# A change to a kernel

A Trainium2 kernel in Tile for eight cores. Each change is traced through the code before it is run; then its result is given, and at the end why.

## The inputs

From the reference program:

~~~python
kernel_name = 'mk_audio_tower_d1_tok_aud1d768_r4_49bbab'
~~~

The reference program's inputs, by name, type and shape, before any split over the cores:

~~~text
x: bfloat16 [8, 80000]
L0_tok_mel_filters: bfloat16 [40, 51]
L0_tok_dct: bfloat16 [13, 40]
L0_tok_w_proj: bfloat16 [13, 192]
L0_tok_b_proj: bfloat16 [192]
L0_attn_W_qkv: bfloat16 [192, 576]
L0_attn_b_qkv: bfloat16 [576]
L0_attn_W_gate: bfloat16 [192, 192]
L0_attn_b_gate: bfloat16 [192]
L0_attn_W_proj: bfloat16 [192, 192]
L0_attn_b_proj: bfloat16 [192]
L0_attn_ln_g: bfloat16 [192]
L0_attn_ln_b: bfloat16 [192]
L0_ffn_w_router: bfloat16 [8, 192]
L0_ffn_expert_bias: bfloat16 [8]
L0_ffn_Wg: bfloat16 [8, 384, 192]
L0_ffn_Wu: bfloat16 [8, 384, 192]
L0_ffn_Wd: bfloat16 [8, 192, 384]
L0_ffn_sg: bfloat16 [384, 192]
L0_ffn_su: bfloat16 [384, 192]
L0_ffn_sd: bfloat16 [192, 384]
~~~

## The kernel

This version passes the check below. Lines that stand in the diff are not repeated here, as marked.

~~~python
import numpy as np
from concourse import mybir, bass
F32 = mybir.dt.float32
BF16 = mybir.dt.bfloat16
I32 = mybir.dt.int32
ACT = mybir.ActivationFunctionType
ALU = mybir.AluOpType
AX = mybir.AxisListType
T = 500
TP = 512
# ... lines 11 to 17 stand in the diff
    win = 0.54 - 0.46 * np.cos(2.0 * np.pi * n / 99.0)
    k = np.arange(51)
    ang = 2.0 * np.pi * np.outer(n, k) / 100.0
    c = np.zeros((128, NCONST), np.float64)
    c[:100, 0:51] = np.cos(ang) * win[:, None]
    c[:100, 51:102] = -np.sin(ang) * win[:, None]
    c[:, 102:230] = np.eye(128)
    c[:, 230:358] = (np.arange(128)[None, :] >= np.arange(128)[:, None])
    bm = np.zeros((96, 6, 17))
    for h in range(6):
        bm[h * 16:(h + 1) * 16, h, :] = 1.0
# ... lines 29 to 48 stand in the diff
    out = outs[0]
    cb, cf = _consts()
# ... lines 51 to 79 stand in the diff
            nc.gpsimd.dma_start(out=lT[:, :, 41], in_=ins["L0_attn_ln_b"][:].rearrange("(k p) -> p k", p=96))
        wqkv = cp.tile([96, 2, 576], BF16, name="wqkv")
# ... lines 82 to 99 stand in the diff
        wua = cp.tile([128, 8 * 576], BF16, name="wua")
        wda = cp.tile([96, 8 * 768], BF16, name="wda")
        for hf in range(2):
            e0 = hf * 4
            nc.sync.dma_start(out=wga[:, e0 * 576:(e0 + 4) * 576].rearrange("p (e f) -> p e f", e=4),
                              in_=ins["L0_ffn_Wg"][e0:e0 + 4, :, :].rearrange("e (p o) d -> p e (o d)", p=128))
            nc.sync.dma_start(out=wua[:, e0 * 576:(e0 + 4) * 576].rearrange("p (e f) -> p e f", e=4),
                              in_=ins["L0_ffn_Wu"][e0:e0 + 4, :, :].rearrange("e (p o) d -> p e (o d)", p=128))
            for k in range(2):
                nc.sync.dma_start(
                    out=wda[:, e0 * 768:(e0 + 4) * 768].rearrange("p (e k f) -> p e k f", e=4, k=2)[:, :, k, :],
                    in_=ins["L0_ffn_Wd"][e0:e0 + 4, k * 96:(k + 1) * 96, :].rearrange("e p f -> p e f"))
        ident = cst[:, 102:230]
# ... lines 113 to 162 stand in the diff
        st = cp.tile([128, 16], F32, name="st")
        nc.vector.reduce_sum(st[:41, 0:1], Mu[:41, :], axis=AX.X)
# ... lines 165 to 236 stand in the diff
                for k in range(2):
                    for fo in range(3):
# ... lines 239 to 311 stand in the diff
            nc.vector.reciprocal(den[:W, :], den[:W, :])
            at = wp.tile([128, 12, 16], BF16, name="at")
            nc.vector.tensor_tensor(at[:W, :, :], nv[:, :, 0:16], den[:W, :, None].broadcast_to([W, 12, 16]), op=ALU.mult)
# ... lines 315 to 326 stand in the diff
                for k in range(2):
                    nc.tensor.matmul(o, lhsT=win(attnT[:, k, :], hf, jj), rhs=wpr[:, k, :], start=False, stop=False, skip_group_check=True)
            fP.append(P_)
            bs = wp.tile([W, 2, 6], F32, name="bs")
            mv = wp.tile([W, 2, 2], F32, name="mv")
            for jj in range(2):
                nc.vector.bn_stats(bs[:, jj, :], P_[:W, jj * 192:(jj + 1) * 192])
            for jj in range(2):
                nc.vector.bn_aggr(mv[:, jj, :], bs[:, jj, :])
            ve = wp.tile([W, 2], F32, name="ve")
            nc.vector.tensor_scalar(ve[:], mv[:, :, 1], 1e-5, None, op0=ALU.add)
            rs = wp.tile([W, 2], F32, name="rs")
            nc.gpsimd.tensor_tensor(rs[:], ve[:], cfs[:W, 5:7], op=ALU.pow)
            xt = wp.tile([W, 2, 192], BF16, name="xt")
            for jj in range(2):
                nc.vector.tensor_scalar(xt[:, jj, :], P_[:W, jj * 192:(jj + 1) * 192], mv[:, jj, 0:1], rs[:, jj:jj + 1],
                                        op0=ALU.subtract, op1=ALU.mult)
            xP = bank(BF16)
            for k in range(2):
                for jj in range(2):
                    nc.tensor.transpose(xP[:96, k * 256 + jj * 128:k * 256 + jj * 128 + W], xt[:, jj, k * 96:(k + 1) * 96], ident[:W, :W])
# ... lines 348 to 353 stand in the diff
                    nc.tensor.matmul(lgP[:W, jj * 8:jj * 8 + 8], lhsT=x_[:, k, jj, :], rhs=wrT[:, k, :], start=(k == 0), stop=(k == 1))
            lg = lgP[:W, :16].rearrange("p (j e) -> p j e", j=2)
            nmx = wp.tile([W, 2], F32, name="nmx")
            nc.vector.tensor_reduce(nmx[:], lg, axis=AX.X, op=ALU.max, negate=True)
            ex = wp.tile([W, 2, 8], F32, name="ex")
            sm = wp.tile([W, 2], F32, name="sm")
            sel = wp.tile([W, 2, 8], F32, name="sel")
            top = wp.tile([W, 2, 8], F32, name="top")
            cm = wp.tile([W, 2, 8], F32, name="cm")
            sc = wp.tile([W, 2], F32, name="sc")
            for jj in range(2):
                nc.scalar.activation(ex[:, jj, :], lg[:, jj, :], ACT.Exp, bias=nmx[:, jj:jj + 1], accum_out=sm[:, jj:jj + 1])
            for jj in range(2):
                nc.vector.scalar_tensor_tensor(sel[:, jj, :], ebias[:W, :], sm[:, jj:jj + 1], ex[:, jj, :], op0=ALU.mult, op1=ALU.add)
# ... lines 368 to 417 stand in the diff
                                     start=(fo == 0), stop=(fo == 2))
# ... lines 419 to 433 stand in the diff
                (recv,) = cc.sems
                cc.remote_dma_broadcast_einops(every[hf][:], o16[hf][:].rearrange("p j d -> p (j d)"), remote_sem=recv,
                                               repeat="R p f -> S p R f")
# ... lines 437 to 444 stand in the diff
~~~

## The check

Each version is built for the chip and then run in the instruction-level simulator with its race detector on. The run must end, and the outputs must be finite and agree with the reference within bounds. A version can fail by a data race, a semaphore race, a deadlock, NaN or inf, wrong values, a read of memory that it has not written, or a refusal by the build. The simulator fills memory that was never written with NaN and refuses most reads of bytes that still belong to an earlier tile. Tile gives a tile its slot at its first write; tiles of one tag take their slots in the order in which the code first writes them, while other ready work may be reordered; a deadlock over slots is found when the kernel is built.

## Change 1, to the kernel above

~~~diff
--- before.py
+++ after.py
@@ -11,7 +11,7 @@
 W = 125
 def input_shard_spec():
     return {"x": (("core_a", "core_b", "hbm"), None)}
-NCONST = 640
+NCONST = 1024
 def _consts():
     import ml_dtypes
     n = np.arange(100)
@@ -29,20 +29,23 @@
     c[:96, 358:460] = bm.reshape(96, 102)
     c[:, 462:470] = np.arange(8)[None, :]
     c[:, 470:598] = 1.0
-    c[:, 598 + 41] = 1.0
+    c[0, 598 + 41] = 1.0
+    c[1, 598 + 42] = 1.0
+    c[1, 641:833] = 1.0
     f = np.zeros((128, 8), np.float32)
     f[:, 0] = 1e-6
-    f[[40, 41, 104, 105], 0] = np.e
+    f[[40, 41, 42, 104, 105, 106], 0] = np.e
     f[:64, 1] = (1.0 + 1e-5) / 192
     f[64:, 1] = 1.0 / 192
     f[:64, 2] = 1e-10
     f[64:, 2] = 1e-5
-    f[[41, 105], 1] = 0.0
-    f[[41, 105], 2] = 1.0
+    f[[41, 42, 105, 106], 1] = 0.0
+    f[[41, 42, 105, 106], 2] = 1.0
     par = (np.arange(128) // 16) % 2
     f[:, 3] = par == 0
     f[:, 4] = par == 1
     f[:, 5:7] = -0.5
+    f[:, 7] = -1.0
     return c.astype(ml_dtypes.bfloat16), f
 def kernel(tc, ins, outs):
     nc = tc.nc
@@ -51,29 +54,34 @@
     cdram = nc.inline_tensor(cb, name="kconst")
     fdram = nc.inline_tensor(cf, name="kconstf")
     with tc.sbuf_pool(name="cst", bufs=1) as cp, tc.sbuf_pool(name="wk", bufs=2) as wp, \
-            tc.psum_pool(name="psm", bufs=5) as pm_, tc.psum_pool(name="psf", bufs=2) as pf_, \
-            tc.psum_pool(name="psk", bufs=1) as pk_:
-        def bank(dt=F32, pool=pm_):
-            return pool.tile([128, 512 if dt == F32 else 1024], dt, name="bank")
+            tc.psum_pool(name="psc", bufs=3) as psc, tc.psum_pool(name="psm", bufs=3) as psm, \
+            tc.psum_pool(name="psf", bufs=2) as psf:
+        def bank(dt=F32, pool=None):
+            return (pool or psm).tile([128, 512 if dt == F32 else 1024], dt, name="bank")
         def row(ap):
             return ap.rearrange("(o d) -> o d", o=1)
-        xs = cp.tile([125, 4, 160], BF16, name="xs")
-        nc.sync.dma_start(out=xs[:], in_=ins["x"][:, :].flatten().rearrange("(p j s) -> p j s", p=125, j=4))
+        nc.scalar.preload_act_table_set("natural_log_exp_and_others")
+        xs = cp.tile([125, 4, 100], BF16, name="xs")
+        nc.sync.dma_start(out=xs[:], in_=ins["x"][:, :].flatten().rearrange("(j p s) -> p j s", p=125, j=4)[:, :, 0:100])
         cst = cp.tile([128, NCONST], BF16, name="cst")
         nc.scalar.dma_start(out=cst[:], in_=cdram[:, :])
+        dct = cp.tile([13, 40], BF16, name="dct")
+        nc.sync.dma_start(out=dct[:], in_=ins["L0_tok_dct"][:, :])
+        wpj = cp.tile([13, 192], BF16, name="wpj")
+        nc.scalar.dma_start(out=wpj[:], in_=ins["L0_tok_w_proj"][:, :])
         mel4 = cp.tile([40, 2, 51], BF16, name="mel4")
         nc.sync.dma_start(out=mel4[:], in_=ins["L0_tok_mel_filters"][:, None, :].broadcast_to([40, 2, 51]))
         cfs = cp.tile([128, 8], F32, name="cfs")
         nc.scalar.dma_start(out=cfs[:], in_=fdram[:, :])
-        dct = cp.tile([13, 40], BF16, name="dct")
-        nc.gpsimd.dma_start(out=dct[:], in_=ins["L0_tok_dct"][:, :])
-        wpj = cp.tile([13, 192], BF16, name="wpj")
-        nc.sync.dma_start(out=wpj[:], in_=ins["L0_tok_w_proj"][:, :])
         Mu = cp.tile([42, 192], BF16, name="Mu")
         nc.gpsimd.dma_start(out=Mu[40:41, :], in_=row(ins["L0_tok_b_proj"][:]))
         nc.gpsimd.dma_start(out=Mu[41:42, :], in_=row(ins["L0_attn_b_proj"][:]))
-        brow = cp.tile([1, 768], BF16, name="brow")
-        lT = cp.tile([96, 2, 42], BF16, name="lT")
+        brow = cp.tile([2, 768], BF16, name="brow")
+        lT = cp.tile([96, 2, 43], BF16, name="lT")
+        lG = cp.tile([96, 2, 43], BF16, name="lG")
+        nc.vector.memset(lT[:], 0.0)
+        nc.vector.memset(lG[:], 0.0)
+        nc.vector.memset(brow[:], 0.0)
         gcol = cp.tile([96, 2], BF16, name="gcol")
         with nc.allow_non_contiguous_dma("two short columns"):
             nc.gpsimd.dma_start(out=gcol[:], in_=ins["L0_attn_ln_g"][:].rearrange("(k p) -> p k", p=96))
@@ -82,18 +90,19 @@
         nc.sync.dma_start(out=wqkv[:], in_=ins["L0_attn_W_qkv"][:, :].rearrange("(k p) d -> p k d", p=96))
         wgt = cp.tile([96, 2, 192], BF16, name="wgt")
         nc.sync.dma_start(out=wgt[:], in_=ins["L0_attn_W_gate"][:, :].rearrange("(k p) d -> p k d", p=96))
-        nc.gpsimd.dma_start(out=brow[:, 0:576], in_=row(ins["L0_attn_b_qkv"][:]))
-        nc.gpsimd.dma_start(out=brow[:, 576:768], in_=row(ins["L0_attn_b_gate"][:]))
+        nc.gpsimd.dma_start(out=brow[0:1, 0:576], in_=row(ins["L0_attn_b_qkv"][:]))
+        nc.gpsimd.dma_start(out=brow[0:1, 576:768], in_=row(ins["L0_attn_b_gate"][:]))
+        nc.gpsimd.dma_start(out=brow[1:2, 0:192], in_=cdram[1:2, 641:833])
         sgs = cp.tile([128, 576], BF16, name="sgs")
         nc.sync.dma_start(out=sgs[:], in_=ins["L0_ffn_sg"][:, :].rearrange("(p o) d -> p (o d)", p=128))
         sus = cp.tile([128, 576], BF16, name="sus")
         nc.sync.dma_start(out=sus[:], in_=ins["L0_ffn_su"][:, :].rearrange("(p o) d -> p (o d)", p=128))
         sds = cp.tile([96, 2, 384], BF16, name="sds")
         nc.sync.dma_start(out=sds[:], in_=ins["L0_ffn_sd"][:, :].rearrange("(k p) f -> p k f", p=96))
+        wr = cp.tile([8, 192], BF16, name="wr")
+        nc.sync.dma_start(out=wr[:], in_=ins["L0_ffn_w_router"][:, :])
         wpr = cp.tile([96, 2, 192], BF16, name="wpr")
         nc.sync.dma_start(out=wpr[:], in_=ins["L0_attn_W_proj"][:, :].rearrange("(k p) d -> p k d", p=96))
-        wr = cp.tile([8, 192], BF16, name="wr")
-        nc.sync.dma_start(out=wr[:], in_=ins["L0_ffn_w_router"][:, :])
         ebias = cp.tile([128, 8], BF16, name="ebias")
         nc.sync.dma_start(out=ebias[:], in_=row(ins["L0_ffn_expert_bias"][:]).broadcast_to([128, 8]))
         wga = cp.tile([128, 8 * 576], BF16, name="wga")
@@ -113,50 +122,50 @@
         tri = cst[:, 230:358]
         bmask = cst[:96, 358:460]
         ones = cst[:, 470:598]
-        onehot41 = cst[0:1, 598:640]
+        rowsel = cst[0:2, 598:641]
         melT = cp.tile([102, 128], BF16, name="melT")
         nc.vector.memset(melT[:], 0.0)
-        lG = cp.tile([96, 2, 42], BF16, name="lG")
-        nc.gpsimd.memset(lG[:], 0.0)
         logE = cp.tile([128, TP], BF16, name="logE")
+        L2 = cp.tile([128, TP], BF16, name="L2")
         kf = cp.tile([96, 2, TP], BF16, name="kf")
         qf = cp.tile([96, 2, TP], BF16, name="qf")
         q2 = cp.tile([96, 2, 2, TP], BF16, name="q2")
         attnT = cp.tile([96, 2, TP], BF16, name="attnT")
         nc.gpsimd.memset(logE[:, T:TP], 0.0)
+        nc.gpsimd.memset(L2[:, T:TP], 0.0)
+        vx = cp.tile([128, 4, 12, 17], BF16, name="vx")
+        nc.gpsimd.memset(vx[:, 0:2, :, :], 1.0)
+        nc.gpsimd.memset(kf[:, :, T:TP], 0.0)
+        nc.gpsimd.memset(qf[:, :, T:TP], 0.0)
+        nc.gpsimd.memset(attnT[:, :, T:TP], 0.0)
         for t in range(2):
-            nc.gpsimd.memset(kf[:, t, T:TP], 0.0)
-            nc.gpsimd.memset(qf[:, t, T:TP], 0.0)
-            nc.gpsimd.memset(attnT[:, t, T:TP], 0.0)
-            for par in range(2):
-                nc.gpsimd.memset(q2[:, t, par, T:TP], 0.0)
-        vx = [cp.tile([128, 12, 17], BF16, name=f"vx{c}") for c in range(4)]
-        for c in range(4):
-            nc.gpsimd.memset(vx[c][:], 1.0)
+            nc.gpsimd.memset(q2[:, t, :, T:TP], 0.0)
+        nc.gpsimd.memset(vx[:, 2:4, :, :], 1.0)
         o16 = [cp.tile([128, 2, 192], BF16, name=f"o16{h}") for h in range(2)]
         for h in range(2):
-            nc.gpsimd.memset(o16[h][:], 0.0)
-        dmy = cp.tile([1, 2], F32, name="dmy")
-        nc.vector.memset(dmy[:], 1.0)
-        nc.scalar.activation(dmy[:, 1:2], dmy[:, 0:1], ACT.Ln)
-        pf = bank(BF16)
-        for j in range(4):
-            nc.tensor.transpose(pf[:100, j * 128:j * 128 + 125], xs[:, j, 0:100], ident[:125, :125])
+            nc.gpsimd.memset(o16[h][96:128], 0.0)
+        H = 250
+        def two(ap):
+            return ap.rearrange("p (t q) -> p t q", t=2)
         fr = cp.tile([100, T], BF16, name="fr")
-        pfv = pf[:100, :512].rearrange("s (j p) -> s j p", j=4)[:, :, :125]
-        frv = fr[:, :].rearrange("s (p j) -> s j p", j=4)
-        nc.vector.tensor_copy(frv[:, 0:2, :], pfv[:, 0:2, :])
-        nc.scalar.copy(frv[:, 2:4, :], pfv[:, 2:4, :])
-        pd = bank()
-        nc.tensor.matmul(pd[:102, :T], lhsT=cst[:100, 0:102], rhs=fr[:], start=True, stop=True)
         pw = cp.tile([102, T], BF16, name="pw")
-        nc.scalar.activation(pw[:], pd[:102, :T], ACT.Square)
+        def front_a(h):
+            pf = bank(BF16)
+            for j in range(2):
+                nc.tensor.transpose(pf[:100, j * 128:j * 128 + W], xs[:, 2 * h + j, :], ident[:W, :W])
+            nc.vector.tensor_copy(two(fr[:, h * H:h * H + H]), two(pf[:100, :256])[:, :, :W])
+            pd = bank(pool=psc)
+            nc.tensor.matmul(pd[:102, :H], lhsT=cst[:100, 0:102], rhs=fr[:, h * H:h * H + H], start=True, stop=True)
+            nc.scalar.activation(pw[:, h * H:h * H + H], pd[:102, :H], ACT.Square)
+        def front_b(h):
+            pe = bank(pool=psc)
+            nc.tensor.matmul(pe[:, :H], lhsT=melT[:], rhs=pw[:, h * H:h * H + H], start=True, stop=True)
+            nc.scalar.activation(logE[:, h * H:h * H + H], pe[:, :H], ACT.Ln, bias=cfs[:, 0:1])
+        front_a(0)
+        front_a(1)
         pt = bank(BF16)
         nc.tensor.transpose(pt[:102, :40], mel4[:, :, :].rearrange("p a b -> p (a b)"), ident[:40, :40])
         nc.vector.tensor_copy(melT[:, :].rearrange("p (a c) -> p a c", a=2)[:, :, 0:40], pt[:102, None, :40].broadcast_to([102, 2, 40]))
-        pe = bank()
-        nc.tensor.matmul(pe[:, :T], lhsT=melT[:], rhs=pw[:], start=True, stop=True)
-        nc.scalar.activation(logE[:, :T], pe[:, :T], ACT.Ln, bias=cfs[:, 0:1])
         pm = bank()
         nc.tensor.matmul(pm[:40, :192], lhsT=dct[:], rhs=wpj[:], start=True, stop=True)
         nc.vector.tensor_copy(Mu[:40, :], pm[:40, :192])
@@ -165,72 +174,45 @@
         nc.vector.tensor_scalar(st[:41, 1:2], st[:41, 0:1], 1.0 / 192, None, op0=ALU.mult)
         Mc = cp.tile([41, 192], BF16, name="Mc")
         nc.vector.tensor_scalar(Mc[:], Mu[:41, :], st[:41, 1:2], None, op0=ALU.subtract)
+        front_b(0)
+        front_b(1)
         sq = cp.tile([96, 2, T], BF16, name="sq")
-        for t in range(2):
-            hcP = bank(pool=pf_)
-            nc.tensor.matmul(hcP[:96, :T], lhsT=Mc[:, t * 96:(t + 1) * 96], rhs=logE[:41, :T], start=True, stop=True)
-            nc.scalar.activation(sq[:, t, :], hcP[:96, :T], ACT.Square)
-        varP = bank(pool=pk_)
-        for t in range(2):
-            nc.tensor.matmul(varP[:, :T], lhsT=ones[:96, :], rhs=sq[:, t, :], start=(t == 0), stop=(t == 1))
         SR = cp.tile([128, T], F32, name="SR")
-        nc.scalar.activation(SR[:], varP[:, :T], ACT.Ln, bias=cfs[:, 2:3], scale=cfs[:, 1:2])
-        nc.scalar.activation(SR[:], SR[:], ACT.Exp, scale=-0.5)
-        L2 = cp.tile([128, TP], BF16, name="L2")
-        nc.gpsimd.memset(L2[:, T:TP], 0.0)
-        nc.vector.tensor_tensor(L2[:, :T], logE[:, :T], SR[:], op=ALU.mult)
+        for h in range(2):
+            hs_ = slice(h * H, h * H + H)
+            hcP = bank(pool=psc)
+            for t in range(2):
+                nc.tensor.matmul(hcP[:96, t * 256:t * 256 + H], lhsT=Mc[:, t * 96:(t + 1) * 96], rhs=logE[:41, hs_], start=True, stop=True)
+            nc.scalar.activation(sq[:, :, hs_], two(hcP[:96, :])[:, :, :H], ACT.Square)
+            varP = bank(pool=psc)
+            for t in range(2):
+                nc.tensor.matmul(varP[:, :H], lhsT=ones[:96, :], rhs=sq[:, t, hs_], start=(t == 0), stop=(t == 1))
+            nc.scalar.activation(SR[:, hs_], varP[:, :H], ACT.Ln, bias=cfs[:, 2:3], scale=cfs[:, 1:2])
+            nc.scalar.activation(SR[:, hs_], SR[:, hs_], ACT.Exp, scale=-0.5)
+            nc.vector.tensor_tensor(L2[:, hs_], logE[:, hs_], SR[:, hs_], op=ALU.mult)
         pmt = bank(BF16)
         for k in range(2):
             nc.tensor.transpose(pmt[:96, k * 64:k * 64 + 41], Mc[:, k * 96:(k + 1) * 96], ident[:41, :41])
-        nc.vector.tensor_copy(lG[:, :, 0:41], pmt[:96, :128].rearrange("p (k m) -> p k m", k=2)[:, :, 0:41])
+        nc.vector.tensor_copy(lG[:, :, 0:41], two(pmt[:96, :128])[:, :, 0:41])
         for k in range(2):
             nc.vector.tensor_scalar(lT[:, k, 0:41], lG[:, k, 0:41], gcol[:, k:k + 1], None, op0=ALU.mult)
-        MW = cp.tile([106, 768], BF16, name="MW")
+        MW = cp.tile([107, 768], BF16, name="MW")
+        wC = bank()
+        for k in range(2):
+            nc.tensor.matmul(wC[64:107, :192], lhsT=lG[:, k, :], rhs=wgt[:, k, :], start=(k == 0), stop=False)
+        nc.tensor.matmul(wC[64:107, :192], lhsT=rowsel, rhs=brow[:, 576:768], start=False, stop=True)
+        nc.vector.tensor_copy(MW[64:107, 576:768], wC[64:107, :192])
         wA = bank()
         for k in range(2):
-            nc.tensor.matmul(wA[:42, :384], lhsT=lT[:, k, :], rhs=wqkv[:, k, 0:384], start=(k == 0), stop=False)
-        nc.tensor.matmul(wA[:42, :384], lhsT=onehot41, rhs=brow[:, 0:384], start=False, stop=True)
-        nc.scalar.copy(MW[:42, 0:384], wA[:42, :384])
+            nc.tensor.matmul(wA[:43, :384], lhsT=lT[:, k, :], rhs=wqkv[:, k, 0:384], start=(k == 0), stop=False)
+        nc.tensor.matmul(wA[:43, :384], lhsT=rowsel, rhs=brow[:, 0:384], start=False, stop=True)
+        nc.vector.tensor_copy(MW[:43, 0:384], wA[:43, :384])
         wB = bank()
         for k in range(2):
-            nc.tensor.matmul(wB[:42, :192], lhsT=lT[:, k, :], rhs=wqkv[:, k, 384:576], start=(k == 0), stop=False)
-        nc.tensor.matmul(wB[:42, :192], lhsT=onehot41, rhs=brow[:, 384:576], start=False, stop=True)
-        nc.vector.tensor_copy(MW[:42, 384:576], wB[:42, :192])
-        wC = bank()
-        for k in range(2):
-            nc.tensor.matmul(wC[64:106, :192], lhsT=lG[:, k, :], rhs=wgt[:, k, :], start=(k == 0), stop=False)
-        nc.tensor.matmul(wC[64:106, :192], lhsT=onehot41, rhs=brow[:, 576:768], start=False, stop=True)
-        nc.vector.tensor_copy(MW[64:106, 576:768], wC[64:106, :192])
-        th = cp.tile([96, 2, T], BF16, name="th")
-        for t in range(2):
-            zP = bank()
-            nc.tensor.matmul(zP[:96, :T], lhsT=MW[64:106, 576 + t * 96:576 + (t + 1) * 96], rhs=L2[64:106, :T], start=True, stop=True)
-            nc.scalar.activation(th[:, t, :], zP[:96, :T], ACT.Tanh, scale=0.5)
-        for t in range(2):
-            kP = bank()
-            nc.tensor.matmul(kP[:96, :T], lhsT=MW[:42, 192 + t * 96:192 + (t + 1) * 96], rhs=L2[:42, :T], start=True, stop=True)
-            kk = wp.tile([96, T], BF16, name="kk")
-            nc.vector.scalar_tensor_tensor(kk[:], th[:, t, :], 1.0, kP[:96, :T], op0=ALU.add, op1=ALU.mult)
-            ek = wp.tile([96, T], BF16, name="ek")
-            nc.scalar.activation(ek[:], kk[:], ACT.Exp, scale=0.5)
-            rk = wp.tile([96, T], BF16, name="rk")
-            nc.vector.tensor_scalar(rk[:], kk[:], 0.0, 0.5, op0=ALU.max, op1=ALU.mult)
-            nc.vector.scalar_tensor_tensor(kf[:, t, :T], ek[:], 1.0, rk[:], op0=ALU.min, op1=ALU.add)
-        for t in range(2):
-            qP = bank()
-            nc.tensor.matmul(qP[:96, :T], lhsT=MW[:42, t * 96:(t + 1) * 96], rhs=L2[:42, :T], start=True, stop=True)
-            eq = wp.tile([96, T], BF16, name="eq")
-            nc.scalar.activation(eq[:], qP[:96, :T], ACT.Exp)
-            rq = wp.tile([96, T], BF16, name="rq")
-            nc.scalar.activation(rq[:], qP[:96, :T], ACT.Relu)
-            nc.vector.scalar_tensor_tensor(qf[:, t, :T], eq[:], 1.0, rq[:], op0=ALU.min, op1=ALU.add)
-            for par in range(2):
-                nc.vector.tensor_scalar(q2[:, t, par, :T], qf[:, t, :T], cfs[:96, 3 + par:4 + par], None, op0=ALU.mult)
-        for c in range(4):
-            vP = bank()
-            nc.tensor.matmul(vP[:, :192], lhsT=L2[:42, c * W:c * W + 128], rhs=MW[:42, 384:576], start=True, stop=True)
-            nc.scalar.copy(vx[c][:W, :, 0:16], vP[:W, :192].rearrange("p (h d) -> p h d", h=12))
-        def expert_weights(g_ap, u_ap, d_ap):
+            nc.tensor.matmul(wB[:43, :192], lhsT=lT[:, k, :], rhs=wqkv[:, k, 384:576], start=(k == 0), stop=False)
+        nc.tensor.matmul(wB[:43, :192], lhsT=rowsel, rhs=brow[:, 384:576], start=False, stop=True)
+        nc.vector.tensor_copy(MW[:43, 384:576], wB[:43, :192])
+        def expert_weights(g_ap, u_ap, d_ap, dscale=None):
             res = []
             for nm, ap in (("wgT", g_ap), ("wuT", u_ap)):
                 tp = bank(BF16)
@@ -239,73 +221,108 @@
                         nc.tensor.transpose(tp[:96, (k * 3 + fo) * 128:(k * 3 + fo + 1) * 128], ap(fo, k), ident)
                 w = wp.tile([96, 2, 384], BF16, name=nm, bufs=3)
                 eng = nc.vector.tensor_copy if nm == "wgT" else nc.scalar.copy
-                eng(w[:], tp[:96, :768].rearrange("p (k f) -> p k f", k=2))
+                eng(w[:], two(tp[:96, :768]))
                 res.append(w)
             tp = bank(BF16)
             for fo in range(3):
                 for k in range(2):
                     nc.tensor.transpose(tp[:, fo * 192 + k * 96:fo * 192 + k * 96 + 96], d_ap(k, fo), ident[:96, :96])
             w = wp.tile([128, 3, 192], BF16, name="wdT", bufs=3)
-            nc.vector.tensor_copy(w[:], tp[:, :576].rearrange("p (o d) -> p o d", o=3))
+            src = tp[:, :576].rearrange("p (o d) -> p o d", o=3)
+            if dscale is None:
+                nc.vector.tensor_copy(w[:], src)
+            else:
+                nc.vector.tensor_scalar(w[:], src, dscale, None, op0=ALU.mult)
             res.append(w)
             return res
         wS = expert_weights(lambda fo, k: sgs[:, fo * 192 + k * 96:fo * 192 + k * 96 + 96],
                             lambda fo, k: sus[:, fo * 192 + k * 96:fo * 192 + k * 96 + 96],
-                            lambda k, fo: sds[:, k, :].rearrange("p (f o) -> p f o", o=3)[:, :, fo])
+                            lambda k, fo: sds[:, k, :].rearrange("p (f o) -> p f o", o=3)[:, :, fo], dscale=0.5)
         pr = bank(BF16)
         for k in range(2):
             nc.tensor.transpose(pr[:96, k * 8:k * 8 + 8], wr[:, k * 96:k * 96 + 96], ident[:8, :8])
         wrT = cp.tile([96, 2, 8], BF16, name="wrT")
-        nc.vector.tensor_copy(wrT[:], pr[:96, :16].rearrange("p (k e) -> p k e", k=2))
-        kvP = bank(pool=pk_)
-        S = None
-        for c in range(4):
+        nc.vector.tensor_copy(wrT[:], two(pr[:96, :16]))
+        th = cp.tile([96, 2, T], BF16, name="th")
+        def qkv(h):
+            hs_ = slice(h * H, h * H + H)
+            zP = bank(pool=psc)
+            for t in range(2):
+                nc.tensor.matmul(zP[:96, t * 256:t * 256 + H], lhsT=MW[64:107, 576 + t * 96:576 + (t + 1) * 96], rhs=L2[64:107, hs_], start=True, stop=True)
+            nc.scalar.activation(th[:, :, hs_], two(zP[:96, :])[:, :, :H], ACT.Tanh, scale=0.5)
+            kP = bank(pool=psc)
+            for t in range(2):
+                nc.tensor.matmul(kP[:96, t * 256:t * 256 + H], lhsT=MW[:43, 192 + t * 96:192 + (t + 1) * 96], rhs=L2[:43, hs_], start=True, stop=True)
+            kk = wp.tile([96, 2, H], BF16, name="kk")
+            nc.vector.scalar_tensor_tensor(kk[:], th[:, :, hs_], 1.0, two(kP[:96, :])[:, :, :H], op0=ALU.add, op1=ALU.mult)
+            ek = wp.tile([96, 2, H], BF16, name="ek")
+            nc.scalar.activation(ek[:], kk[:], ACT.Exp, scale=0.5)
+            qP = bank(pool=psc)
+            for t in range(2):
+                nc.tensor.matmul(qP[:96, t * 256:t * 256 + H], lhsT=MW[:43, t * 96:(t + 1) * 96], rhs=L2[:43, hs_], start=True, stop=True)
+            eq = wp.tile([96, 2, H], BF16, name="eq")
+            nc.scalar.activation(eq[:], two(qP[:96, :])[:, :, :H], ACT.Exp, bias=cfs[:96, 7:8])
+            nc.vector.scalar_tensor_tensor(qf[:, :, hs_], eq[:], 1.0, two(qP[:96, :])[:, :, :H], op0=ALU.min, op1=ALU.max)
+            for par in range(2):
+                nc.vector.tensor_scalar(q2[:, :, par, hs_], qf[:, :, hs_], cfs[:96, 3 + par:4 + par], None, op0=ALU.mult)
+            rk = wp.tile([96, 2, H], BF16, name="rk")
+            nc.vector.tensor_scalar(rk[:], kk[:], 0.0, 0.5, op0=ALU.max, op1=ALU.mult)
+            nc.vector.scalar_tensor_tensor(kf[:, :, hs_], ek[:], 1.0, rk[:], op0=ALU.min, op1=ALU.add)
+            vP = bank()
+            for j in range(2):
+                c = 2 * h + j
+                nc.tensor.matmul(vP[:, j * 192:j * 192 + 192], lhsT=L2[:43, c * W:c * W + 128], rhs=MW[:43, 384:576], start=True, stop=True)
+            nc.scalar.copy(vx[:W, 2 * h:2 * h + 2, :, 0:16], vP[:W, :384].rearrange("p (j h d) -> p j h d", j=2, h=12))
+        kvP = bank(pool=psf)
+        A, S = {}, {}
+        def scores(c):
             c0 = c * W
-            A = []
             for r in range(3):
-                sP = bank()
+                sP = bank(pool=psc)
                 for t in range(2):
                     nc.tensor.matmul(sP[:, t * 256:t * 256 + 256].rearrange("p (a q) -> p a q", a=2),
                                      lhsT=kf[32 * r:32 * r + 32, t, c0:c0 + 128],
                                      rhs=q2[32 * r:32 * r + 32, t, :, c0:c0 + 128], start=True, stop=True)
                 a = wp.tile([128, 4, 128], BF16, name=f"A{r}")
                 sv = sP[:, :].rearrange("p (a q) -> p a q", a=4)
-                if r == 0:
+                if r == 2:
                     nc.vector.tensor_tensor(a[:], sv, tri[:, None, :].broadcast_to([128, 4, 128]), op=ALU.mult)
                 else:
                     nc.scalar.copy(a[:], sv)
                     nc.gpsimd.affine_select(a[:], a[:], pattern=[[0, 4], [1, 128]], compare_op=ALU.is_ge,
                                             fill=0.0, base=0, channel_multiplier=-1)
-                A.append(a)
+                A[c, r] = a
+        def state(c):
+            c0 = c * W
+            ktP = bank(BF16)
+            for t in range(2):
+                nc.tensor.transpose(ktP[:W, t * 96:t * 96 + 96], kf[:, t, c0:c0 + W], ident[:96, :96])
+            kt = wp.tile([128, 192], BF16, name="kt")
+            nc.scalar.copy(kt[:W, :], ktP[:W, :192])
+            for t in range(2):
+                nc.tensor.matmul(kvP[:96, t * 102:t * 102 + 102], lhsT=kt[:W, t * 96:t * 96 + 96],
+                                 rhs=vx[:W, c, 6 * t:6 * t + 6, :].rearrange("p h d -> p (h d)"),
+                                 start=(c == 0 and t == 0), stop=(c == 2), skip_group_check=True)
+            S[c] = wp.tile([96, 2, 102], BF16, name="S")
+            nc.vector.tensor_tensor(S[c][:], two(kvP[:96, :204]), bmask[:, None, :].broadcast_to([96, 2, 102]), op=ALU.mult)
+        def av(c):
+            c0 = c * W
             nP = bank()
             first = True
             if c > 0:
                 for t in range(2):
-                    nc.tensor.matmul(nP[:, t * 102:t * 102 + 102], lhsT=qf[:, t, c0:c0 + 128], rhs=S[:, t, :],
+                    nc.tensor.matmul(nP[:, t * 102:t * 102 + 102], lhsT=qf[:, t, c0:c0 + 128], rhs=S[c - 1][:, t, :],
                                      start=first, stop=False, skip_group_check=True)
                     first = False
             n = 0
-            for r in range(3):
+            for r in (2, 0, 1):
                 for t in range(2):
                     for par in range(2):
-                        h = 6 * t + 2 * r + par
+                        hd = 6 * t + 2 * r + par
                         n += 1
-                        nc.tensor.matmul(nP[:, h * 17:h * 17 + 17], lhsT=A[r][:W, 2 * t + par, :], rhs=vx[c][:W, h, :],
+                        nc.tensor.matmul(nP[:, hd * 17:hd * 17 + 17], lhsT=A[c, r][:W, 2 * t + par, :], rhs=vx[:W, c, hd, :],
                                          start=first, stop=(n == 12), skip_group_check=True)
                         first = False
-            if c < 3:
-                ktP = bank(BF16)
-                for t in range(2):
-                    nc.tensor.transpose(ktP[:W, t * 96:t * 96 + 96], kf[:, t, c0:c0 + W], ident[:96, :96])
-                kt = wp.tile([128, 192], BF16, name="kt")
-                nc.scalar.copy(kt[:W, :], ktP[:W, :192])
-                for t in range(2):
-                    nc.tensor.matmul(kvP[:96, t * 102:t * 102 + 102], lhsT=kt[:W, t * 96:t * 96 + 96],
-                                     rhs=vx[c][:W, 6 * t:6 * t + 6, :].rearrange("p h d -> p (h d)"),
-                                     start=(c == 0 and t == 0), stop=(c == 2), skip_group_check=True)
-                S = wp.tile([96, 2, 102], BF16, name="S")
-                nc.vector.tensor_tensor(S[:], kvP[:96, :204].rearrange("p (t f) -> p t f", t=2),
-                                        bmask[:, None, :].broadcast_to([96, 2, 102]), op=ALU.mult)
             nv = nP[:W, :204].rearrange("p (h d) -> p h d", h=12)
             den = wp.tile([128, 12], F32, name="den")
             nc.vector.tensor_scalar(den[:W, :], nv[:, :, 16], 1e-6, None, op0=ALU.add)
@@ -315,12 +332,15 @@
             atP = bank(BF16)
             for t in range(2):
                 nc.tensor.transpose(atP[:96, t * 128:t * 128 + W], at[:W, 6 * t:6 * t + 6, :].rearrange("p h d -> p (h d)"), ident[:W, :W])
-            nc.vector.tensor_copy(attnT[:, :, c0:c0 + W], atP[:96, :256].rearrange("p (t q) -> p t q", t=2)[:, :, :W])
+            nc.scalar.copy(attnT[:, :, c0:c0 + W], two(atP[:96, :256])[:, :, :W])
         def win(ap, hf, jj):
             return ap[:, 250 * hf:250 * hf + 256].rearrange("p (q j) -> p q j", j=2)[:, :, jj]
         fP, xf, cmb, cact = [], [], [], []
-        for hf in range(2):
-            P_ = bank(pool=pf_)
+        key = cp.tile([1, 8], F32, name="key")
+        ks = cp.tile([1, 8], F32, name="ks")
+        eid = cp.tile([1, 8], I32, name="eid")
+        def post(hf):
+            P_ = bank(pool=psf)
             for jj in range(2):
                 o = P_[:, jj * 192:(jj + 1) * 192]
                 nc.tensor.matmul(o, lhsT=win(logE[:42, :], hf, jj), rhs=Mu[:], start=(jj == 0), stop=False, skip_group_check=True)
@@ -348,6 +368,8 @@
             x_ = cp.tile([96, 2, 2, W], BF16, name=f"xf{hf}")
             nc.vector.tensor_copy(x_[:], xP[:96, :512].rearrange("p (k j q) -> p k j q", k=2, j=2)[:, :, :, :W])
             xf.append(x_)
+        def route(hf):
+            x_ = xf[hf]
             lgP = bank()
             for jj in range(2):
                 for k in range(2):
@@ -368,50 +390,56 @@
                 nc.vector.max(top[:, jj, :], sel[:, jj, :])
                 nc.vector.scalar_tensor_tensor(cm[:, jj, :], sel[:, jj, :], top[:, jj, 1:2], ex[:, jj, :], op0=ALU.is_ge, op1=ALU.mult,
                                                accum_out=sc[:, jj:jj + 1])
-            ac = wp.tile([W, 2, 8], BF16, name="ac")
+            ac = cp.tile([W, 2, 8], BF16, name=f"ac{hf}")
             nc.vector.tensor_scalar(ac[:], cm[:], 0.0, None, op0=ALU.is_gt)
             cact.append(ac)
+            if hf == 0:
+                ctP = bank()
+                for jj in range(2):
+                    nc.tensor.matmul(ctP[:1, :8], lhsT=ones[:W, 0:1], rhs=ac[:, jj, :], start=(jj == 0), stop=(jj == 1))
+                nc.vector.scalar_tensor_tensor(key[:], ctP[:1, :8], 8.0, cst[0:1, 462:470], op0=ALU.mult, op1=ALU.add)
+                nc.vector.max(ks[:], key[:])
+                nc.vector.tensor_copy(eid[:], ks[:])
+                nc.vector.tensor_scalar(eid[:], eid[:], 7, None, op0=ALU.bitwise_and)
             rd = wp.tile([W, 2], F32, name="rd")
             nc.vector.scalar_tensor_tensor(rd[:], sm[:], 1e-9, sc[:], op0=ALU.mult, op1=ALU.add)
             nc.vector.reciprocal(rd[:], rd[:])
             cb_ = cp.tile([W, 2, 8], F32, name=f"cmb{hf}")
             nc.vector.tensor_tensor(cb_[:], cm[:], rd[:, :, None].broadcast_to([W, 2, 8]), op=ALU.mult)
             cmb.append(cb_)
-            if hf == 0:
-                ctP = bank()
-                for jj in range(2):
-                    nc.tensor.matmul(ctP[:1, :8], lhsT=ones[:W, 0:1], rhs=ac[:, jj, :], start=(jj == 0), stop=(jj == 1))
-                key = cp.tile([1, 8], F32, name="key")
-                nc.vector.scalar_tensor_tensor(key[:], ctP[:1, :8], 8.0, cst[0:1, 462:470], op0=ALU.mult, op1=ALU.add)
-                ks = cp.tile([1, 8], F32, name="ks")
-                nc.vector.max(ks[:], key[:])
-                eid = cp.tile([1, 8], I32, name="eid")
-                nc.vector.tensor_copy(eid[:], ks[:])
-                nc.vector.tensor_scalar(eid[:], eid[:], 7, None, op0=ALU.bitwise_and)
-        def ffn_h(hf, w):
+        def ffn_h(hf, w, form="silu"):
             hs = wp.tile([128, 3, 250], BF16, name="hs", bufs=3)
             x_ = xf[hf]
             for fo in range(3):
-                P_ = bank()
+                P_ = bank(pool=psc)
                 for i in range(2):
                     for k in range(2):
                         nc.tensor.matmul(P_[:, i * 256:i * 256 + 250], lhsT=w[i][:, k, fo * 128:(fo + 1) * 128],
                                          rhs=x_[:, k, :, :].rearrange("p j q -> p (j q)"), start=(k == 0), stop=(k == 1))
                 sg = wp.tile([128, 250], BF16, name="sg", bufs=3)
-                nc.scalar.activation(sg[:], P_[:, 0:250], ACT.Silu)
-                nc.vector.tensor_tensor(hs[:, fo, :], sg[:], P_[:, 256:506], op=ALU.mult)
+                if form == "tanh":
+                    nc.scalar.activation(sg[:], P_[:, 0:250], ACT.Tanh, scale=0.5)
+                    t1 = wp.tile([128, 250], BF16, name="t1", bufs=2)
+                    nc.vector.scalar_tensor_tensor(t1[:], sg[:], 1.0, P_[:, 0:250], op0=ALU.add, op1=ALU.mult)
+                    nc.vector.tensor_tensor(hs[:, fo, :], t1[:], P_[:, 256:506], op=ALU.mult)
+                else:
+                    nc.scalar.activation(sg[:], P_[:, 0:250], ACT.Silu)
+                    if form == "twice":
+                        nc.vector.scalar_tensor_tensor(hs[:, fo, :], sg[:], 2.0, P_[:, 256:506], op0=ALU.mult, op1=ALU.mult)
+                    else:
+                        nc.vector.tensor_tensor(hs[:, fo, :], sg[:], P_[:, 256:506], op=ALU.mult)
             return hs
         acc = [cp.tile([128, 2, 192], F32, name=f"acc{h}") for h in range(2)]
         def shared(hf):
-            hs = ffn_h(hf, wS)
+            hs = ffn_h(hf, wS, "tanh" if hf == 0 else "twice")
             for jj in range(2):
                 for fo in range(3):
                     nc.tensor.matmul(fP[hf][:W, jj * 192:(jj + 1) * 192], lhsT=hs[:, fo, jj * W:jj * W + W], rhs=wS[2][:, fo, :],
                                      start=False, stop=(jj == 1 and fo == 2), skip_group_check=True)
-            nc.scalar.copy(acc[hf][:W, :, :], fP[hf][:W, :384].rearrange("p (j d) -> p j d", j=2))
+            nc.scalar.copy(acc[hf][:W, :, :], two(fP[hf][:W, :384]))
         def routed(hf, w, e, dst):
             hs = ffn_h(hf, w)
-            yP = bank(pool=pk_)
+            yP = bank()
             for jj in range(2):
                 for fo in range(3):
                     nc.tensor.matmul(yP[:W, jj * 192:(jj + 1) * 192], lhsT=hs[:, fo, jj * W:jj * W + W], rhs=w[2][:, fo, :],
@@ -419,15 +447,10 @@
             for jj in range(2):
                 nc.vector.scalar_tensor_tensor(dst[:W, jj, :], yP[:W, jj * 192:(jj + 1) * 192],
                                                cmb[hf][:, jj, bass.ds(e, 1)], acc[hf][:W, jj, :], op0=ALU.mult, op1=ALU.add)
-        shared(0)
-        wE, es = [], []
-        for i in range(2):
-            e = nc.values_load(eid[0:1, i:i + 1], engines=[mybir.EngineType.PE, mybir.EngineType.DVE], min_val=0, max_val=7)
-            es.append(e)
-            wE.append(expert_weights(lambda fo, k: wga[:, bass.ds(e * 576 + fo * 192 + k * 96, 96)],
-                                     lambda fo, k: wua[:, bass.ds(e * 576 + fo * 192 + k * 96, 96)],
-                                     lambda k, fo: wda[:, bass.ds(e * 768 + k * 384 + fo, 128, 3)]))
-            routed(0, wE[i], e, acc[0] if i == 0 else o16[0])
+        def routed_weights(e):
+            return expert_weights(lambda fo, k: wga[:, bass.ds(e * 576 + fo * 192 + k * 96, 96)],
+                                  lambda fo, k: wua[:, bass.ds(e * 576 + fo * 192 + k * 96, 96)],
+                                  lambda k, fo: wda[:, bass.ds(e * 768 + k * 384 + fo, 128, 3)])
         every = [cp.tile([128, 8, 384], BF16, name=f"every{h}") for h in range(2)]
         def send(hf):
             with tc.collective(replica_groups=[list(range(8))], shared_outs=[every[hf][:]], sems=1) as cc:
@@ -437,8 +460,56 @@
                 cc.wait_inc(recv, 16, acquire=[every[hf][:]])
             ov = out[:, 250 * hf:250 * hf + 250, :].rearrange("r (p j) d -> p r (j d)", j=2)
             nc.sync.dma_start(out=ov, in_=every[hf][:W, :, :])
+        qkv(0)
+        scores(0)
+        state(0)
+        qkv(1)
+        scores(1)
+        av(0)
+        state(1)
+        scores(2)
+        av(1)
+        state(2)
+        post(0)
+        scores(3)
+        av(2)
+        route(0)
+        av(3)
+        shared(0)
+        PEe, DVEe = mybir.EngineType.PE, mybir.EngineType.DVE
+        es = [nc.values_load(eid[0:1, i:i + 1], engines=[PEe, DVEe], min_val=0, max_val=7) for i in range(2)]
+        post(1)
+        route(1)
+        wE = [routed_weights(es[0])]
+        shared(1)
+        ct2 = bank()
+        for hf in range(2):
+            for jj in range(2):
+                nc.tensor.matmul(ct2[:1, :8], lhsT=ones[:W, 0:1], rhs=cact[hf][:, jj, :], start=(hf + jj == 0), stop=(hf + jj == 2))
+        xa = cp.tile([1, 8], F32, name="xa")
+        xm = cp.tile([1, 8], F32, name="xm")
+        xn = cp.tile([1, 1], F32, name="xn")
+        xk = cp.tile([1, 8], F32, name="xk")
+        xo = cp.tile([1, 8], F32, name="xo")
+        xi = cp.tile([1, 9], I32, name="xi")
+        nc.vector.tensor_scalar(xa[:], ct2[:1, :8], 0.5, None, op0=ALU.is_gt)
+        nc.vector.scalar_tensor_tensor(xm[:], key[:], ks[:, 1:2], xa[:], op0=ALU.is_lt, op1=ALU.mult, accum_out=xn[:])
+        nc.vector.scalar_tensor_tensor(xk[:], xm[:], 8.0, cst[0:1, 462:470], op0=ALU.mult, op1=ALU.add)
+        nc.vector.max(xo[:], xk[:])
+        nc.vector.tensor_copy(xi[:, 0:8], xo[:])
+        nc.vector.tensor_copy(xi[:, 8:9], xn[:])
+        nc.vector.tensor_scalar(xi[:, 0:8], xi[:, 0:8], 7, None, op0=ALU.bitwise_and)
+        nx = nc.values_load(xi[0:1, 8:9], min_val=0, max_val=6)
+        with tc.If(nx > 0):
+            with tc.For_i(0, nx) as i:
+                e = nc.values_load(xi[0:1, bass.ds(i, 1)], engines=[PEe, DVEe], min_val=0, max_val=7)
+                w = routed_weights(e)
+                for hf in range(2):
+                    routed(hf, w, e, acc[hf])
+        routed(0, wE[0], es[0], acc[0])
+        wE.append(routed_weights(es[1]))
+        routed(0, wE[1], es[1], o16[0])
         send(0)
-        shared(1)
         routed(1, wE[0], es[0], acc[1])
         routed(1, wE[1], es[1], o16[1])
         send(1)
~~~

### Trace

1. Hunks in the diff's order.
 - Constants: `NCONST` becomes 1024. `c[0, 639]` and `c[1, 640]` form a two-row selector, `c[1, 641:833]` is a row of ones, `cfs` rows 42 and 106 become one-rows, and column 7 is -1.
 - Pools are now psc 3, psm 3, psf 2. `xs` changes layout; `brow`, `lT` and `lG` grow and are zeroed.
 - The front end runs in halves (`front_a`, `front_b`). `vx` becomes one tile, and the `o16` memset shrinks to rows 96:128.
 - `MW` gains a row; `rowsel` has K=2.
 - `expert_weights` gains `dscale`. The projections go into `qkv` and the chunk loop is split into `scores`, `state`, `av`; `win` is unchanged.
 - The `hf` loop is split into `post` and `route`. `ffn_h` gains forms.
 - The tail is a new schedule, with an `If`/`For_i` for further experts.

2. PSUM: 3 + 3 + 2 = 8 banks, each tile one 2 KiB bank, which is all of PSUM. psf holds `kvP`, `fP[0]`, then `fP[1]`. The third needs `kvP` free, and its last read is in `state(2)`, called before `post(1)`. No cycle there. In psc and psm each tile is evacuated before a third successor is needed: in `av` the last read of `nP` comes before `atP` is written.

3. Frames: `"(j p s) -> p j s"` puts frame 125j+p in `xs[p, j]`. `front_a(1)` transposes j=2,3 into `fr` columns 250..374 and 375..499. Order is natural, as the old `(p j)` interleave also gave. Agreed.

4. Row 42: `melT` column 42 stays zero, so Ln(0+e)=1. `SR` has scale 0, bias 1, hence exp(0)=1, and `L2[42]`=1. `rowsel` is columns 598..640: row 0 selects output row 41, row 1 selects row 42. `brow[1, 0:192]` is 1 by DMA from columns 641:833 (192 wide), and the rest of row 1 is memset to 0. So qP = q+1, and `max(min(exp(qP-1),1), qP)` equals elu(q)+1. The k and v columns get 0. For the gate, row 106 is 1 times a zero weight. The values hold.

5. Does a second `start=True` in the bank damage `hcP`, `zP`, `kP`, `qP`? Each t is a single finished matmul on columns 0..249 or 256..505. The Trainium skill's PSUM page says that `first_mm` clears bits and not data, so the first half stays readable. `varP` accumulates alone in its bank. For `eq`/`qP` and `kk`/`kP` only one tensor operand is in PSUM, as the same page requires.

6. Slots in wk, two per tag: `A` of chunk 2 takes chunk 0's slot after `av(0)`; chunk 3 follows `av(1)`. `S[2]` takes `S[0]`'s slot, last read in `av(1)`, which precedes `state(2)`. Weights, three slots: `wS`, `wE[0]`, the loop's `w`, then `wE[1]` in the slot of `wS`, whose last use is `shared(1)`, earlier. Closed.

7. Windows of 128 in the new order. `qkv(0)`, c=1 reads `L2` columns 125..252; both halves of `L2` are already written. `scores(0)` reads 0..127, inside half 0. `scores(1)` reads `kf`, `q2` 125..252 and follows `qkv(1)`. `scores(3)` reads 375..502, where 500.. is memset. `av(1)` reads `qf` 125..252, after `qkv(1)`. All written.

8. `post(0)` has a window as well. The call order is `av(0)`, `state(1)`, `scores(2)`, `av(1)`, `state(2)`, `post(0)`, `scores(3)`, `av(2)`. Its matmul is `lhsT=win(attnT[:, k, :], hf, jj)`, and `win` is `ap[:, 250 * hf:250 * hf + 256]` viewed as `(q j)` with `[:, :, jj]`. For hf=0, jj=0 it reads columns 0,2,…,254; for jj=1, columns 1,3,…,255. Who has written 250..255?
 - `attnT[:, :, c0:c0 + W]` covers 0..124 in `av(0)` and 125..249 in `av(1)`.
 - `av(2)` covers 250..374, and is called after `post(0)`.
 - The memset is `attnT[:, :, T:TP]`, columns 500..511 only.
So columns 250..255 have no writer before this read. `attnT` is a single cst tile, written nowhere else in the printed lines.

9. Could the schedule put `av(2)` first? Its copy overlaps the earlier read at 250..255, so tracked WAR order makes the copy wait for the matmul. The unwritten read is thus fixed on every schedule. In the old code, the post-attention loop stood after all four chunks, so the same window found columns 250..255 filled.

10. Does the garbage stay out of use? Columns 250..255 are tokens q=125..127, which become output rows 125..127 of `P_`, and the printed readers take `P_[:W]`, rows 0..124. The outputs may therefore stay finite. The operand itself is nevertheless six columns of NaN fill on 96 partitions, fetched by the PE for k=0 and 1. The check counts such a read of unwritten memory, by a plain matmul, as a failure whether or not the result is used. For hf=1 the window is 250..505, covered by `av(2)`, `av(3)` and the memset.

11. The rest briefly. `o16` rows 0..124 are written by `routed` before `send`, and 125..127 by the memset. `ct2` starts at 0 and stops at hf+jj=2, its last trip. `xi` column 8 holds the count, at most 6 once the top two keys are excluded. `dscale=0.5` fits the doubled forms: 2·silu·u in "twice", and (tanh(x/2)+1)·x·u in "tanh". `acc[1]` is written by `shared(1)` before the loop. Whether `preload_act_table_set` is accepted is not shown.

12. Weighing: the arithmetic, slots and banks close. One fault is certain on every schedule: `post(0)` reads `attnT` columns 250..255 before `av(2)` writes them. The remaining doubt is whether such a fill confined to discarded rows is caught. The forecast is a failure as a read of memory never written, with NaN on the way as the other name for it.

Verdict before the run: it reads memory that it has not written, or goes out of bounds (chance of passing: 22 in 100).

### Result

The version read memory that it had not written, or went out of bounds.

~~~text
concourse.bass_interp.WorkerFailure: Worker process crashed during simulation: 1 (exit code 1), 2 (exit code 1), 3 (exit code 1), 4 (exit code 1), 5 (exit code 1), 6 (exit code 1), 7 (exit code 1), 8 (exit code 1)
Worker 1 raised RuntimeError: Attempt to read data for sbuf tensor attnT_171 (id: 34) accessed memory that's partially uninitialized
(The other workers' errors are in this exception's `raised`, and on stderr.)
~~~

## Trying a fix

Step 8 found it: the refused tensor `attnT` (printed as `attnT_171`, id 34) is partially uninitialized because `post(0)` reads columns 250..255 before `av(2)`. Six initialised columns are needed; a memset supplies them and keeps the call order. The `logE` window is already full.

~~~diff
--- before.py
+++ after.py
@@ -139,4 +139,5 @@
         nc.gpsimd.memset(qf[:, :, T:TP], 0.0)
         nc.gpsimd.memset(attnT[:, :, T:TP], 0.0)
+        nc.gpsimd.memset(attnT[:, :, 2 * W:2 * W + 6], 0.0)
         for t in range(2):
             nc.gpsimd.memset(q2[:, t, :, T:TP], 0.0)
~~~

The columns 250..255 now hold zeros when `post(0)` reads them, and only rows 125..127 of `P_` take them. `av(2)` overwrites the columns later, ordered behind the memset and the read, so `post(1)` sees real values. No tile, slot or bank is added. The remaining risk is a fault that the early stop hid, most likely in the runtime `If` and `For_i` tail or its weight slots. A pass is more likely than not. Chance of passing: 75 in 100.

The patched version passed the check.

The pass confirms that the six columns were the whole refusal and that the check catches no other fault in this run. The `If`/`For_i` tail was built, but its body runs only where `nx > 0`, and no printed output shows the value of `nx`, so the pass does not show that the body was executed. The patched version was not run on a chip. The patch cures the fault. It keeps every part of the change and its call order, for one more Pool memset that `post(0)` and `av(2)` must follow. Calling `post(0)` after `av(2)` would also mend it, but would give up its early place.

## Why change 1 failed

The rule comes from the message and step 10: a plain matmul's read of partly uninitialized SBUF is refused, whatever becomes of the result. Before the change the post-attention loop stood after all four chunks, so chunk 2 had already filled the columns that the 256-wide window takes past the first 250.

On a chip this read is likely harmless: by the Trainium skill's TensorE page a matmul is `lhsT.T @ rhs`, so those six columns reach only output rows 125..127, and the readers take `P_[:W]`, W=125. Not run on a chip.

The trace in hindsight. Step 8 decided it, by running `win` for hf=0 against the list of writers of `attnT`, and it holds. Step 9 holds too: the later copy must wait for the earlier read, so no schedule fills the columns first. The result settles step 12's doubt: a fill confined to discarded rows is still refused, at the read itself. Step 11 left `preload_act_table_set` open; the run reached the simulator, so the build accepted it. The patched version's pass agrees with steps 2 and 6, which found no deadlock over banks or slots.

To carry over. When a change moves a consumer ahead of some of its producers, recompute the full window it reads, padding columns included, against what has been written by that call; here a 256-wide window over 250-wide halves reached six columns into the next half.
